# A change to a kernel

A Trainium2 kernel in raw Bass. Each change is traced through the code before it is run; then its result is given, and at the end why.

## The inputs

From the reference program:

~~~python
kernel_name = 'mk_rec_standalone_d1_rec_r8_469b24'
~~~

The reference program's inputs, by name, type and shape:

~~~text
r_dense: float32 [2048, 13]
r_sparse: int32 [2048, 26]
L0_rec_embed_tables: float32 [26, 12500, 32]
L0_rec_att_w_w: float32 [32, 8]
L0_rec_att_w_b: float32 [8]
L0_rec_att_d_w: float32 [8, 1]
L0_rec_att_d_b: float32 [1]
L0_rec_fin_w: float32 [45, 1]
L0_rec_fin_b: float32 [1]
~~~

## The kernel

This version passes the check below. Parts that the changes do not touch are left out, as marked.

~~~python
from contextlib import ExitStack
import concourse.bass as bass
from concourse import mybir
P = 128
G = 4
COL_TILES = 4
PAIRS_C = 4
PAIRS_G = COL_TILES * PAIRS_C
TILE = P // COL_TILES
GROUPS_B = 8
ROWS_G = P // GROUPS_B
PAIRS_B = GROUPS_B * PAIRS_G
RING = 4
HIDDEN = 6
BATCH = 4
ROWS_SP = 32
SP_FIELD = 24
TILES_SP = (1, 2, 2, 2)
PLACED = 2
SP_PLACE = 23
SP_FIRST = 13
LOOK = (3, 9, 15, 19)
CHUNKS = 7
CHUNK_ROWS = 14
PART_ROWS = CHUNKS * CHUNK_ROWS
CHUNK_DT = mybir.dt.float16
PARTS = 2
HALVES = (slice(0, 4), slice(4, 7))
TILE_FIELDS = (1, 2, 4, 5, 6, 8, 9, 10, 11, 13, 14, 16, 18, 20, 22)
ONEHOTS = 3
CHUNK_BLOCKS = 4
CHUNK_FIELDS = {0: 1, 1: 6, 2: 11, 3: 17}
SPLIT_FIELD = {2: 4, 3: 8}
DMA_SCRATCH = 8192
DIRECT_LAST = 21
FIRST_FIELDS = 13
def layout(n_fields, n_dense):
    at, cols = 0, {}
    for name, width in (("offset", n_fields), ("w", TILE), ("fin", GROUPS_B * TILE), ("d", 2 * TILE), ("bias_a", 1),
                        ("bias_s", 1), ("dense_w", n_dense), ("fin_b", 1), ("ident", P),
                        ("look_chunk", CHUNKS), ("look_row", CHUNK_ROWS)):
        cols[name] = slice(at, at + width)
        at += width
    return cols, at
def attention_fm(nc, dense, sparse, tables, params, look_index, sp_index, chunk_numbers, out):
    f32, i32, f32r = mybir.dt.float32, mybir.dt.int32, mybir.dt.float32r
    ALU, ACT, AX = mybir.AluOpType, mybir.ActivationFunctionType, mybir.AxisListType
    B, F = sparse.shape
    assert P * CHUNKS <= 2 ** 11
    V, D = tables.shape[1:]
    N_DENSE = dense.shape[1]
    T = B // P
    QUADS = T // G
    PAIRS = F * (F - 1) // 2
    GROUPS = -(-PAIRS // PAIRS_G)
    BANKS = -(-GROUPS // GROUPS_B)
    FULL = BANKS - 1
    LAST = PAIRS - (GROUPS - 1) * PAIRS_G
    LAST_C = -(-LAST // COL_TILES)
    EARLY_PAIRS = FULL * PAIRS_B
    END_GROUPS = GROUPS - FULL * GROUPS_B
    WIDTH = (GROUPS - 1) * PAIRS_G + LAST_C * COL_TILES
    COPIES = F - 1
    LOOKS = len(LOOK)
    assert P * PART_ROWS >= V and P * PART_ROWS - V <= V and LOOK[-1] < F - 1 and CHUNK_ROWS * D <= PAIRS_C * P
    TILES_Q = LOOKS * G
    TILES = QUADS * TILES_Q
    assert len(TILE_FIELDS) + 1 == TILES_Q and CHUNK_BLOCKS == LOOKS
    def place_of(tile):
        return tile // TILES_Q, tile % TILES_Q // G, tile % G
    def tiles_beside(q, f):
        if f == 0:
            return list(range(G)) if q == 0 else []
        at = G + q * TILES_Q
        fields = TILE_FIELDS + (F,)
        return [at + k for k, beside in enumerate(fields) if beside == f and at + k < TILES]
    for q in range(QUADS):
        for f in TILE_FIELDS:
            for tile in tiles_beside(q, f):
                of, n, g = place_of(tile)
                assert f + 1 < LOOK[n] if of == q else of == q + 1 and LOOK[n] < f
    SHARED_LAST = next(f for f in range(F) if f * (f + 1) // 2 >= (GROUPS_B + 1) * PAIRS_G) - 3
    look_bank, shared_through = [], []
    for q in range(QUADS):
        for f in range(F + 1):
            for tile in tiles_beside(q, f):
                look_bank.append(1 if f <= SHARED_LAST and look_bank and look_bank[-1] == 0 else 0)
        shared_through.append(max(tile for tile in range(len(look_bank)) if look_bank[tile]) + 1)
    def taken_before(tile):
        return max([t + 1 for t in range(tile) if look_bank[t] == look_bank[tile]], default=0)
    def gathers_of(f):
        if f in LOOK:
            return 0
        return G - PLACED if f == SP_FIELD else G
    PLACED_COLS = slice((G - PLACED) * D, G * D)
    assert FIRST_FIELDS <= SP_FIRST < SP_PLACE < SP_FIELD and len(TILES_SP) == QUADS and max(TILES_SP) <= PLACED
    assert SP_FIELD not in LOOK
    assert G * D == P and B % (P * G) == 0 and RING < GROUPS and 1 < END_GROUPS
    pieces = []
    for f in range(F):
        a, end = f * (f - 1) // 2, f * (f + 1) // 2
        while a < end:
            b = min(end, (a // PAIRS_G + 1) * PAIRS_G)
            pieces.append((f, a, b))
            a = b
    PIECES = len(pieces)
    def pieces_before_field(f):
        return sum(1 for piece in pieces if piece[0] < f)
    def pieces_through_group(g):
        return sum(1 for piece in pieces if piece[1] < (g + 1) * PAIRS_G)
    def groups_of(f):
        first, end = f * (f - 1) // 2 // PAIRS_G, f * (f + 1) // 2 // PAIRS_G
        return list(range(first, GROUPS if f == F - 1 else end)) if f else []
    batch_ends = [gr for gr in range(GROUPS) if gr == GROUPS - 1 or
                  gr % BATCH == BATCH - 1 and gr < FULL * GROUPS_B or
                  gr == GROUPS - 4]
    assert groups_of(F - 1) == [GROUPS - 3, GROUPS - 2, GROUPS - 1] and groups_of(F - 2) == [GROUPS - 4]
    BATCHES = len(batch_ends)
    def batches_through_group(gr):
        return 1 + sum(1 for end in batch_ends if end < gr)
    def place(gr):
        return gr % BATCH * 2 + gr % GROUPS_B // BATCH
    EARLY_FIELD = 1 + next(f for f in range(F) if FULL * GROUPS_B in groups_of(f))
    assert EARLY_FIELD < F - 1
    def pairs_c(gr):
        return PAIRS_C if gr < GROUPS - 1 else LAST_C
    def turned_by_dve(q, f):
        return f == F - 1 or q == QUADS - 1 and f >= DIRECT_LAST
    copies = [(q, f) for q in range(QUADS) for f in range(1, F) if not turned_by_dve(q, f)]
    cols, _ = layout(F, N_DENSE)
    ctx = ExitStack()
    with ctx:
        def sb(name, shape, dt=f32):
            return ctx.enter_context(nc.sbuf_tensor(name, shape, dt))
        def psum(name, shape):
            return ctx.enter_context(nc.psum_tensor(name, shape, f32))
        def sem(name):
            return ctx.enter_context(nc.semaphore(name))
        par = sb("par", [P, params.shape[1]])
        ids = sb("ids", [P, T, F], i32)
        clamped = sb("clamped", [P, T, F])
        rows_first = sb("rows_first", [P, G, FIRST_FIELDS], i32)
        rows = sb("rows", [P, T, F], i32)
        emb = sb("emb", [P, F, G * D])
        emb_placed = sb("emb_placed", [P, QUADS, PLACED * D])
        sp_ids = sb("sp_ids", [T, P], i32)
        sp_rows = sb("sp_rows", [T, P], i32)
        look_parts = sb("look_parts", [P, LOOKS, CHUNKS, PARTS, CHUNK_ROWS * D], f32r)
        index = sb("index", [QUADS * LOOKS * G, P], i32)
        index_chunk = sb("index_chunk", [QUADS * LOOKS * G, P], CHUNK_DT)
        spread = sb("spread", [QUADS * LOOKS * G, G], CHUNK_DT)
        chunk_of = sb("chunk_of", [P, CHUNK_BLOCKS, G * P], CHUNK_DT)
        look_id = sb("look_id", [P, LOOKS, T])
# ... lines 154 to 158 left out
        look_masked = sb("look_masked", [P, D, CHUNK_ROWS])
        emb_t = sb("emb_t", [P, COPIES, P])
        ring = sb("ring", [P, RING, PAIRS_C, COL_TILES, P])
        hidden = sb("hidden", [P, HIDDEN, PAIRS_C * P])
        shared = sb("shared", [P, 2 * PAIRS_C * P + 2 * G * WIDTH])
# ... lines 164 to 173 left out
        index_clamped, index_wrap, index_part = (
            final[0:QUADS * LOOKS * G].rearrange("p g e -> p (g e)")[:, G * P + i * P:G * P + (i + 1) * P] for i in range(3))
        sp_clamped, sp_wrap = (score[0:T].rearrange("p g e -> p (g e)")[:, i * P:(i + 1) * P] for i in range(2))
        neg_max = sb("neg_max", [P, G])
        neg_max_early = sb("neg_max_early", [P, G])
# ... lines 179 to 194 left out
        prob = sb("prob", [P, T])
        turned = [psum(f"turned{i}", [P, PAIRS_C, P]) for i in range(2)]
        first = [psum(f"first{i}", [P, PAIRS_C * P]) for i in range(2)]
        sums_s = psum("sums_s", [P, PAIRS_C * P])
        sums_f = psum("sums_f", [P, PAIRS_C * P])
        back = psum("back", [P, PAIRS_C, P])
        back_end = first[1][:].rearrange("p (c b) -> p c b", b=P)
        assert GROUPS % 2 == 1
        looked_own = psum("looked_own", [P, PAIRS_C * P])
        looked_rows = [bank[:, 0:CHUNK_ROWS * D] for bank in (looked_own[:], back[:].rearrange("p c b -> p (c b)"))]
        chunk_first = first[0][:, 0:G * P]
        chunk_here = [turned[i][:, 2, 0:CHUNKS] for i in range(2)]
        ids_first_in = sem("ids_first_in")
        ids_in = sem("ids_in")
        offsets_in = sem("offsets_in")
        par_in = sem("par_in")
        feats_in = sem("feats_in")
        rows_steps = sem("rows_steps")
        rows_first_ready = sem("rows_first_ready")
        rows_ready = sem("rows_ready")
        sp_ids_in = sem("sp_ids_in")
        sp_steps = sem("sp_steps")
        sp_rows_ready = sem("sp_rows_ready")
        sp_gathered = [sem(f"sp_gathered{i}") for i in range(sum(TILES_SP))]
        placed_gathered = sem("placed_gathered")
        placed = sem("placed")
        gathered = [sem(f"gathered{f}") for f in range(F)]
        transposed = sem("transposed")
        turned_made = sem("turned_made")
        look_table_in = [sem(f"look_table_in{n}") for n in range(len(LOOK))]
        look_table_first_in = sem("look_table_first_in")
        look_high_made = [sem(f"look_high_made{n}") for n in range(len(LOOK))]
        look_low_made = [sem(f"look_low_made{n}") for n in range(len(LOOK))]
        spread_made = sem("spread_made")
        chunk_first_spread = sem("chunk_first_spread")
        index_in = sem("index_in")
        index_steps = sem("index_steps")
        index_chunk_made = sem("index_chunk_made")
        chunk_numbers_home = sem("chunk_numbers_home")
        chunk_of_first_in = sem("chunk_of_first_in")
        chunk_of_in = [sem(f"chunk_of_in{i}") for i in range(CHUNK_BLOCKS)]
        chunk_here_made = sem("chunk_here_made")
        look_id_steps = sem("look_id_steps")
        look_mask_made = sem("look_mask_made")
# ... lines 239 to 274 left out
        def scores_in_bank(places):
            return back[:].rearrange("p c (e g j) -> p e g c j", g=G, j=COL_TILES)[:, places]
        def finals_in_bank(places, bank):
            return bank.rearrange("p c (j e g) -> p e g c j", e=GROUPS_B, g=G)[:, places]
        every = slice(0, GROUPS_B)
        end_whole = slice(0, GROUPS_B, 2)
        end_last = slice(place(GROUPS - 1), place(GROUPS - 1) + 1)
        assert END_GROUPS == BATCH + 1
        def pairs_of(tile, gr, n):
            cut = tile[:, :, gr * PAIRS_G:(gr + n) * PAIRS_G]
            return cut.rearrange("p g (e c j) -> p e g c j", c=PAIRS_C, j=COL_TILES)
        def chunk_numbers_of(block, n=1):
            rows = chunk_numbers[block:block + n].rearrange("k x -> (k x)").unsqueeze(0)
            return rows.broadcast_to((P, n * G * P))
        block = ctx.enter_context(nc.Block())
        @block.sync
        def _(sp):
            by_tile = sparse.rearrange("(p t) f -> p t f", t=T)
            sp.dma_start(ids[:, 0:G], by_tile[:, 0:G]).then_inc(ids_first_in, 16)
            sp.dma_start(ids[:, G:], by_tile[:, G:]).then_inc(ids_in, 16)
            sp.dma_start(index[:], look_index).then_inc(index_in, 16)
            sp.dma_start(sp_ids[:], sp_index).then_inc(sp_ids_in, 16)
            stacked = tables.rearrange("f v d -> (f v) d")
            def load_table(n):
                rows_n = stacked[LOOK[n] * V:LOOK[n] * V + P * PART_ROWS].rearrange(
                    "(p c i) d -> p c (i d)", p=P, c=CHUNKS)
                if n == 0:
                    sp.dma_start(raw[n][:, HALVES[0]], rows_n[:, HALVES[0]]).then_inc(look_table_first_in, 16)
                    sp.dma_start(raw[n][:, HALVES[1]], rows_n[:, HALVES[1]]).then_inc(look_table_in[n], 16)
                else:
                    sp.dma_start(raw[n], rows_n).then_inc(look_table_in[n], 16)
            load_table(0)
            load_table(1)
            sp.wait_ge(sp_rows_ready, 1)
            tiles = 0
            for q in range(QUADS):
                for i in range(PLACED - TILES_SP[q], PLACED):
                    t = q * G + G - PLACED + i
                    for p in range(0, P, ROWS_SP):
                        if tiles == 0 and p == P // 4:
                            sp.wait_ge(look_low_made[0], len(HALVES))
                            load_table(2)
                        if tiles == 0 and p == P // 2:
                            sp.wait_ge(linear_steps, 3)
                            sp.wait_ge(look_low_made[1], len(HALVES))
                            load_table(3)
                        _, at = nc.values_load_multi_w_load_instructions(
                            sp_rows[t:t + 1, p:p + ROWS_SP], engines=(mybir.EngineType.SP,), min_val=0,
                            max_val=F * V - 1, skip_runtime_bounds_check_because="rows are clamped to their table")
                        for k in range(ROWS_SP):
                            sp.dma_start(emb_placed[p + k:p + k + 1, q, i * D:(i + 1) * D],
                                         stacked[bass.ds(at[k], 1), :]).then_inc(sp_gathered[tiles], 16)
                    tiles += 1
            sp.wait_ge(prob_done, 1)
            sp.dma_start(out.rearrange("(p t) -> p t", t=T), prob[:]).then_inc(stored, 16)
            sp.wait_ge(stored, 16)
        @block.gpsimd
        def _(pool):
            stacked = tables.rearrange("f v d -> (f v) d")
            pool.wait_ge(rows_first_ready, 1)
            for q in range(QUADS):
                for f in range(F):
                    if q == 0 and f == FIRST_FIELDS:
                        pool.wait_ge(rows_ready, 1)
                    if q == 0 and f == SP_FIRST:
                        for n in range(QUADS):
                            for i in range(PLACED - TILES_SP[n]):
                                t = n * G + G - PLACED + i
                                pool.indirect_dma_start(
                                    emb_placed[:, n, i * D:(i + 1) * D], None, stacked,
                                    bass.IndirectOffsetOnAxis(ap=rows[:, t, SP_FIELD:SP_FIELD + 1], axis=0),
                                ).then_inc(placed_gathered, 16)
                    if q and gathers_of(f):
                        pool.wait_ge(transposed, (q - 1) * F + f + 1)
                    for g in range(gathers_of(f)):
                        if q == 0 and f < FIRST_FIELDS:
                            row, at = rows_first[:, g, f:f + 1], f * V * D
                        else:
                            row, at = rows[:, q * G + g, f:f + 1], 0
                        pool.indirect_dma_start(
                            emb[:, f, g * D:(g + 1) * D], None, stacked, bass.IndirectOffsetOnAxis(ap=row, axis=0),
                            element_offset=at,
                        ).then_inc(gathered[f], 16)
# ... lines 358 to 387 left out
                def beside(f):
                    for tile in tiles_beside(q, f):
                        look_up(tile)
                def first_products(gr):
                    pe.wait_ge(pieces_done, q * PIECES + pieces_through_group(gr))
                    if gr >= 2:
                        pe.wait_ge(relu_done, q * GROUPS + (gr - 1))
                    if gr == 1 and q:
                        pe.wait_ge(final_done, q * BANKS)
                    n = pairs_c(gr)
                    for j in range(COL_TILES):
                        mm = nc.tensor.matmul(first[gr % 2][j * TILE:(j + 1) * TILE, 0:n * P], w,
                                              ring[:, gr % RING, 0:n, j, :], start=True, stop=True)
                    mm.then_inc(first_done, 1)
                def final_products(gr):
                    n, e = gr // GROUPS_B, gr % GROUPS_B
                    if e == 0 and n:
                        pe.wait_ge(second_f_done, q * FULL + n)
                    row = fin[:, place(gr), :]
                    for j in range(COL_TILES):
                        mm = nc.tensor.matmul(sums_f[j * TILE:(j + 1) * TILE, 0:pairs_c(gr) * P], row,
                                              ring[:, gr % RING, 0:pairs_c(gr), j, :], start=e == 0,
                                              stop=e == GROUPS_B - 1 or gr >= GROUPS - 2, skip_group_check=True)
                    mm.then_inc(finals_done, 1)
# ... lines 412 to 437 left out
                def scores_back(n):
                    pe.wait_ge(second_s_done, q * BANKS + (n + 1))
                    if n < FULL:
                        pe.wait_ge(final_done, q * BANKS + (n + 1))
                    for c in range(PAIRS_C):
                        mm = nc.tensor.transpose(back[:, c, :], second_s[:, c * P:(c + 1) * P], ident)
                    mm.then_inc(back_s_done, 1)
# ... lines 445 to 472 left out
        def _(act):
            act.dma_start(par[:, cols["offset"]], params[:, cols["offset"]]).then_inc(offsets_in, 16)
            rest = slice(cols["offset"].stop, params.shape[1])
            act.dma_start(par[:, rest], params[:, rest]).then_inc(par_in, 16)
            act.dma_start(feats[:], dense.rearrange("(p t) n -> p t n", t=T)).then_inc(feats_in, 16)
            act.wait_ge(index_chunk_made, 1)
            act.dma_start(chunk_numbers.rearrange("k (r p) -> (k r) p", p=P), index_chunk[:]
                          ).then_inc(chunk_numbers_home, 16)
            def make_high(n, part):
                act.wait_ge(look_table_first_in if n == 0 and part == 0 else look_table_in[n], 16)
                nc.scalar.activation(look_parts[:, n, HALVES[part], 0, :], raw[n][:, HALVES[part]], ACT.Copy
                                     ).then_inc(look_high_made[n], 1)
            make_high(0, 0)
            make_high(0, 1)
            act.wait_ge(chunk_numbers_home, 16)
            act.dma_start(chunk_of[:, 1:].rearrange("p n b -> p (n b)"), chunk_numbers_of(1, LOOKS - 1)
                          ).then_inc(chunk_of_first_in, 16)
            act.wait_ge(par_in, 16)
            make_high(1, 0)
            make_high(1, 1)
            for q in range(QUADS):
                def relu_group(gr):
                    act.wait_ge(first_done, q * GROUPS + (gr + 1))
                    if gr >= HIDDEN:
                        act.wait_ge(scores_done, q * BATCHES + batches_through_group(gr - HIDDEN))
                    cut = slice(0, pairs_c(gr) * P)
                    nc.scalar.activation(hidden[:, gr % HIDDEN, cut], first[gr % 2][:, cut], ACT.Relu,
                                         bias=par[:, cols["bias_a"]]).then_inc(relu_done, 1)
                def copy_finals(n):
                    act.wait_ge(finals_done, q * GROUPS + (n + 1) * GROUPS_B)
                    if n:
                        act.wait_ge(back_f_done, q * BANKS + n)
                    nc.scalar.activation(second_f[:], sums_f[:], ACT.Copy).then_inc(second_f_done, 1)
                def copy_scores(n):
                    act.wait_ge(scores_done, q * BATCHES + batches_through_group(min((n + 1) * GROUPS_B, GROUPS) - 1))
                    if n:
                        act.wait_ge(back_s_done, q * BANKS + n)
                    nc.scalar.activation(second_s[:], sums_s[:], ACT.Identity,
                                         bias=par[:, cols["bias_s"]]).then_inc(second_s_done, 1)
                def finals_home(n):
                    act.wait_ge(back_f_done, q * BANKS + (n + 1))
                    whole = GROUPS_B if n < FULL else END_GROUPS - 1
                    mv = nc.scalar.activation(pairs_of(final, n * GROUPS_B, whole),
                                              finals_in_bank(every, back[:]) if n < FULL else finals_in_bank(end_whole, back_end), ACT.Copy)
                    if n == FULL:
                        end = final[:, :, (GROUPS - 1) * PAIRS_G:].rearrange("p g (c j) -> p g c j", j=COL_TILES)
                        mv = nc.scalar.activation(end, finals_in_bank(end_last, back_end)[:, 0, :, 0:LAST_C, :], ACT.Copy)
                    mv.then_inc(final_done, 1)
                def scores_home(n):
                    act.wait_ge(back_s_done, q * BANKS + (n + 1))
                    nc.scalar.activation(pairs_of(score, n * GROUPS_B, GROUPS_B), scores_in_bank(every),
                                         ACT.Copy).then_inc(score_done, 1)
                def exponentiate_early():
                    act.wait_ge(early_max_done, q + 1)
                    for g in range(G):
                        nc.scalar.activation(expd[:, g, 0:EARLY_PAIRS], score[:, g, 0:EARLY_PAIRS], ACT.Exp,
                                             bias=neg_max_early[:, g:g + 1],
                                             accum_out=early[:, 0, g:g + 1]).then_inc(early_exp_done, 1)
                def place_rows():
                    act.wait_ge(placed_gathered, (QUADS * PLACED - sum(TILES_SP)) * 16)
                    for i in range(sum(TILES_SP[:q]), sum(TILES_SP[:q + 1])):
                        act.wait_ge(sp_gathered[i], P * 16)
                    nc.scalar.activation(emb[:, SP_FIELD, PLACED_COLS], emb_placed[:, q, :], ACT.Copy
                                         ).then_inc(placed, 1)
                def load_chunks(n):
                    block = (q + 1) * LOOKS + n
                    if block < QUADS * LOOKS:
                        act.wait_ge(onehot_made, (block - LOOKS + 1) * G)
                        act.dma_start(chunk_of[:, n], chunk_numbers_of(block)).then_inc(chunk_of_in[n], 16)
                def copy_turned(f):
                    if (q, f) in copies:
                        act.wait_ge(transposed, q * F + (f + 1))
                        if q or f > 1:
                            act.wait_ge(pieces_done, q * PIECES + pieces_before_field(2 if f == 2 else f - 1))
                        nc.scalar.activation(turned[f % 2][:, 0, :], emb_t[:, f, :], ACT.Copy).then_inc(turned_made, 1)
                copy_turned(1)
                for f in range(1, F):
                    if f == SP_PLACE:
                        place_rows()
                    copy_turned(f + 1)
                    for n in range(LOOKS):
                        if f == CHUNK_FIELDS[n]:
                            load_chunks(n)
                    if q == 0:
                        for n in range(2, LOOKS):
                            for part in range(len(HALVES)):
                                if f == SPLIT_FIELD[n] - 1:
                                    make_high(n, part)
                    done = groups_of(f)
                    for gr in done:
                        relu_group(gr)
                        if gr == done[-1] and f == EARLY_FIELD:
                            exponentiate_early()
                        if gr % GROUPS_B == GROUPS_B - 1:
                            copy_finals(gr // GROUPS_B)
                        if gr and gr % GROUPS_B == 0:
                            finals_home(gr // GROUPS_B - 1)
# ... lines 570 to 572 left out
                finals_home(FULL)
                act.wait_ge(max_done, q + 1)
                for g in range(G):
                    nc.scalar.activation(expd[:, g, EARLY_PAIRS:], score[:, g, EARLY_PAIRS:PAIRS], ACT.Exp,
                                         bias=neg_max[:, g:g + 1],
                                         accum_out=late[:, 0, g:g + 1]).then_inc(late_exp_done, 1)
                    if g == 1:
                        act.wait_ge(rise_done, q + 1)
                        nc.scalar.activation(fade[:], rise[:], ACT.Exp).then_inc(fade_done, 1)
            act.wait_ge(logit_done, 1)
            nc.scalar.activation(decay[:], logit[:], ACT.Exp, scale=-1.0).then_inc(decay_done, 1)
        @block.vector
        def _(dve):
            dve.wait_ge(ids_first_in, 16)
            nc.vector.tensor_scalar(clamped[:, 0:G, 0:FIRST_FIELDS], ids[:, 0:G, 0:FIRST_FIELDS], float(-V), float(V - 1),
                                    ALU.max, ALU.min).then_inc(rows_steps, 1)
            dve.wait_ge(rows_steps, 1)
            nc.vector.tensor_scalar(wrap[:, 0:G, 0:FIRST_FIELDS], clamped[:, 0:G, 0:FIRST_FIELDS], 0.0, float(V),
                                    ALU.is_lt, ALU.mult).then_inc(rows_steps, 1)
            dve.wait_ge(rows_steps, 2)
            nc.vector.tensor_tensor(rows_first[:], clamped[:, 0:G, 0:FIRST_FIELDS], wrap[:, 0:G, 0:FIRST_FIELDS], ALU.add
                                    ).then_inc(rows_first_ready, 1)
            dve.wait_ge(par_in, 16)
            nc.vector.tensor_copy(spread[:], par[0:QUADS * LOOKS * G, cols["ident"]][:, 0:G]).then_inc(spread_made, 1)
            dve.wait_ge(index_in, 16)
            nc.vector.tensor_scalar(index_clamped[:], index[:], float(-V), float(V - 1), ALU.max, ALU.min
                                    ).then_inc(index_steps, 1)
            dve.wait_ge(index_steps, 1)
            nc.vector.tensor_scalar(index_wrap[:], index_clamped[:], 0.0, float(V), ALU.is_lt, ALU.mult
                                    ).then_inc(index_steps, 1)
            dve.wait_ge(index_steps, 2)
            nc.vector.scalar_tensor_tensor(index_part[:], index_clamped[:], -0.5 * (CHUNK_ROWS - 1), index_wrap[:],
                                           ALU.add, ALU.add).then_inc(index_steps, 1)
            dve.wait_ge(index_steps, 3)
            nc.vector.tensor_scalar(index_wrap[:], index_part[:], 1.0 / CHUNK_ROWS, 2.0 ** 23, ALU.mult, ALU.add
                                    ).then_inc(index_steps, 1)
            dve.wait_ge(index_steps, 4)
            nc.vector.tensor_scalar(index_chunk[:], index_wrap[:], -2.0 ** 23, None, ALU.add
                                    ).then_inc(index_chunk_made, 1)
            dve.wait_ge(par_in, 16)
            dve.wait_ge(sp_ids_in, 16)
            nc.vector.tensor_scalar(sp_clamped[:], sp_ids[:], float(-V), float(V - 1), ALU.max, ALU.min
                                    ).then_inc(sp_steps, 1)
            dve.wait_ge(sp_steps, 1)
            nc.vector.tensor_scalar(sp_wrap[:], sp_clamped[:], 0.0, float(V), ALU.is_lt, ALU.mult).then_inc(sp_steps, 1)
            dve.wait_ge(sp_steps, 2)
            nc.vector.scalar_tensor_tensor(sp_rows[:], sp_clamped[:], float(SP_FIELD * V), sp_wrap[:], ALU.add, ALU.add
                                           ).then_inc(sp_rows_ready, 1)
            def make_onehot(tile, f):
                of, n, g = place_of(tile)
                numbers, here = chunk_of[:, n, g * P:(g + 1) * P], chunk_here[f % 2]
                if of == 0 and n == 0:
                    dve.wait_ge(chunk_first_spread, 1)
                    numbers, here = chunk_first[:, g * P:(g + 1) * P], par[:, cols["look_chunk"]]
                elif of == 0:
                    dve.wait_ge(chunk_of_first_in, 16)
                else:
                    dve.wait_ge(chunk_of_in[n], of * 16)
                if tile >= ONEHOTS:
                    dve.wait_ge(looked, tile - ONEHOTS + 1)
                shape = (P, CHUNKS, P)
                nc.vector.tensor_tensor(onehot[:, tile % ONEHOTS], numbers.unsqueeze(1).broadcast_to(shape),
                                        here.unsqueeze(2).broadcast_to(shape), ALU.is_equal).then_inc(onehot_made, 1)
            def make_low(n, part):
                dve.wait_ge(look_high_made[n], part + 1)
                nc.vector.tensor_tensor(look_parts[:, n, HALVES[part], 1, :], raw[n][:, HALVES[part]],
                                        look_parts[:, n, HALVES[part], 0, :], ALU.subtract).then_inc(look_low_made[n], 1)
# ... lines 640 to 643 left out
            make_onehot(2, 0)
            dve.wait_ge(rows_first_ready, 1)
            dve.wait_ge(ids_in, 16)
            nc.vector.tensor_scalar(clamped[:], ids[:], float(-V), float(V - 1), ALU.max, ALU.min).then_inc(rows_steps, 1)
            dve.wait_ge(rows_steps, 3)
            nc.vector.tensor_scalar(wrap, clamped[:], 0.0, float(V), ALU.is_lt, ALU.mult).then_inc(rows_steps, 1)
            dve.wait_ge(offsets_in, 16)
            offset = par[:, cols["offset"]].unsqueeze(1).broadcast_to((P, T, F))
            nc.vector.tensor_tensor(moved, clamped[:], offset, ALU.add).then_inc(rows_steps, 1)
            dve.wait_ge(rows_steps, 5)
            nc.vector.tensor_tensor(rows[:], moved, wrap, ALU.add).then_inc(rows_ready, 1)
            dve.wait_ge(rows_ready, 1)
            for n, f in enumerate(LOOK):
                made = n * 4
                nc.vector.tensor_tensor(look_id[:, n, :], clamped[:, :, f], wrap[:, :, f], ALU.add
                                        ).then_inc(look_id_steps, 1)
                dve.wait_ge(look_id_steps, made + 1)
                nc.vector.tensor_scalar(look_part[:, n, :], look_id[:, n, :], 1.0 / CHUNK_ROWS,
                                        -0.5 * (CHUNK_ROWS - 1) / CHUNK_ROWS, ALU.mult, ALU.add
                                        ).then_inc(look_id_steps, 1)
                dve.wait_ge(look_id_steps, made + 2)
                nc.vector.tensor_scalar(look_chunk[:, n, :], look_part[:, n, :], 2.0 ** 23, -2.0 ** 23,
                                        ALU.add, ALU.add).then_inc(look_id_steps, 1)
                dve.wait_ge(look_id_steps, made + 3)
                nc.vector.scalar_tensor_tensor(look_i[:, n, :], look_chunk[:, n, :], float(-CHUNK_ROWS),
                                               look_id[:, n, :], ALU.mult, ALU.add).then_inc(look_id_steps, 1)
            dve.wait_ge(look_id_steps, 4 * LOOKS)
            rows_of = par[:, cols["look_row"]].unsqueeze(1).broadcast_to((P, LOOKS * T, CHUNK_ROWS))
            i_of = look_i[:].rearrange("p n t -> p (n t)").unsqueeze(2).broadcast_to((P, LOOKS * T, CHUNK_ROWS))
            nc.vector.tensor_tensor(look_mask[:].rearrange("p n t i -> p (n t) i"), rows_of, i_of, ALU.is_equal
                                    ).then_inc(look_mask_made, 1)
            for here in chunk_here:
                nc.vector.tensor_copy(here, par[:, cols["look_chunk"]]).then_inc(chunk_here_made, 1)
            dve.wait_ge(look_mask_made, 1)
            dve.wait_ge(chunk_here_made, 2)
            dve.wait_ge(feats_in, 16)
            dense_w = par[:, cols["dense_w"]].unsqueeze(1).broadcast_to((P, T, N_DENSE))
            nc.vector.tensor_tensor(feats_w[:], feats[:], dense_w, ALU.mult).then_inc(linear_steps, 1)
            dve.wait_ge(linear_steps, 1)
            nc.vector.tensor_reduce(linear[:], feats_w[:], AX.X, ALU.add).then_inc(linear_steps, 1)
            dve.wait_ge(linear_steps, 2)
            nc.vector.tensor_scalar(linear_b[:], linear[:], par[:, cols["fin_b"]], None, ALU.add).then_inc(linear_steps, 1)
            for q in range(QUADS):
                def turn_field(f):
                    if f in LOOK:
                        dve.wait_ge(look_summed, q * TILES_Q + (LOOK.index(f) + 1) * G)
                    if gathers_of(f):
                        dve.wait_ge(gathered[f], (q + 1) * (16 * gathers_of(f)))
                    if f == SP_FIELD:
                        dve.wait_ge(placed, q + 1)
                    if turned_by_dve(q, f):
                        dve.wait_ge(pieces_done, q * PIECES + pieces_before_field(f - 1))
                        tr = nc.vector.transpose(turned[f % 2][:, 0, :], emb[:, f, :])
                    if f < COPIES:
                        tr = nc.vector.transpose(emb_t[:, f, :], emb[:, f, :])
                    tr.then_inc(transposed, 1)
                def take_looked(tile):
                    of, n, g = place_of(tile)
                    dve.wait_ge(looked, tile + 1)
                    if tile:
                        dve.wait_ge(look_summed, tile)
                    mask = look_mask[:, n, of * G + g:of * G + g + 1, :].broadcast_to((P, D, CHUNK_ROWS))
                    nc.vector.tensor_tensor(look_masked[:], looked_rows[look_bank[tile]].rearrange("p (i d) -> p d i", d=D), mask,
                                            ALU.mult).then_inc(look_masked_done, 1)
                    dve.wait_ge(look_masked_done, tile + 1)
                    nc.vector.tensor_reduce(emb[:, LOOK[n], g * D:(g + 1) * D], look_masked[:], AX.X, ALU.add
                                            ).then_inc(look_summed, 1)
                def pair_products(f, a, b):
                    gr, at = a // PAIRS_G, a % PAIRS_G
                    i = a - f * (f - 1) // 2
                    n = b - a
                    if q == 0 and at == 0 and gr in raw_group.values():
                        dve.wait_ge(look_low_made[max(n for n in raw_group if raw_group[n] == gr)], len(HALVES))
                    if at == 0 and gr >= RING:
                        dve.wait_ge(finals_done, q * GROUPS + (gr - RING + 1))
                    slot = ring[:, gr % RING].rearrange("p c j b -> p (c j) b")
                    nc.vector.tensor_tensor(slot[:, at:at + n, :], emb_t[:, i:i + n, :],
                                            turned[f % 2][:, 0, :].unsqueeze(1).broadcast_to((P, n, P)),
                                            ALU.mult).then_inc(pieces_done, 1)
                end_tile = G + (q + 1) * TILES_Q
                made_at_end = [G + q * TILES_Q, G + q * TILES_Q + 1] if q else []
                if q == 0:
                    for tile in tiles_beside(q, 0)[:-1]:
                        take_looked(tile)
                        if tile == 0:
                            for part in range(len(HALVES)):
                                make_low(1, part)
                        if tile < 2:
# ... lines 732 to 734 left out
                for f in range(F):
                    if q == 0:
                        for n in range(2, LOOKS):
                            for part in range(len(HALVES)):
                                if f == SPLIT_FIELD[n]:
                                    make_low(n, part)
# ... lines 741 to 782 left out
                dve.wait_ge(late_max_done, q + 1)
                nc.vector.tensor_tensor(neg_max[:], neg_max_early[:], neg_max_late[:], ALU.min).then_inc(max_done, 1)
                dve.wait_ge(max_done, q + 1)
                nc.vector.tensor_tensor(rise[:], neg_max[:], neg_max_early[:], ALU.subtract).then_inc(rise_done, 1)
# ... lines 787 to 789 left out
                for g in range(G):
                    dve.wait_ge(late_exp_done, q * G + (g + 1))
                    if g == G - 1:
                        dve.wait_ge(faded_done, q + 1)
                        nc.vector.tensor_tensor(total[:, 0], faded[:, 0], late[:, 0], ALU.add).then_inc(total_done, 1)
                    nc.vector.tensor_tensor_reduce(
                        out=expd[:, g, EARLY_PAIRS:], in0=expd[:, g, EARLY_PAIRS:],
                        in1=final[:, g, EARLY_PAIRS:PAIRS], scale=1.0, scalar=0.0, op0=ALU.mult, op1=ALU.add,
                        accum_out=late[:, 1, g:g + 1]).then_inc(late_num_done, 1)
                    if g == 1:
                        dve.wait_ge(fade_done, q + 1)
                        dve.wait_ge(early_num_done, (q + 1) * G)
                        nc.vector.tensor_tensor(faded[:], early[:], fade[:].unsqueeze(1).broadcast_to((P, 2, G)),
                                                ALU.mult).then_inc(faded_done, 1)
                dve.wait_ge(total_done, q * 2 + 1)
                nc.vector.reciprocal(inv[:], total[:, 0]).then_inc(inv_done, 1)
                dve.wait_ge(late_num_done, (q + 1) * G)
                nc.vector.tensor_tensor(total[:, 1], faded[:, 1], late[:, 1], ALU.add).then_inc(total_done, 1)
                dve.wait_ge(total_done, (q + 1) * 2)
                dve.wait_ge(inv_done, q + 1)
                nc.vector.tensor_tensor(pooled[:, q * G:(q + 1) * G], total[:, 1], inv[:], ALU.mult).then_inc(pooled_done, 1)
            dve.wait_ge(pooled_done, QUADS)
            dve.wait_ge(linear_steps, 3)
            nc.vector.tensor_tensor(logit[:], pooled[:], linear_b[:], ALU.add).then_inc(logit_done, 1)
            dve.wait_ge(decay_done, 1)
            nc.vector.tensor_scalar(decay1[:], decay[:], 1.0, None, ALU.add).then_inc(decay1_done, 1)
            dve.wait_ge(decay1_done, 1)
            nc.vector.reciprocal(prob[:], decay1[:]).then_inc(prob_done, 1)
def lay_out_params(att_w, att_b, att_d, att_d_b, fin_w, fin_b, n_fields, vocab):
    import numpy as np
    D, H = att_w.shape
# ... lines 821 to 846 left out
def kernel(r_dense, r_sparse, L0_rec_embed_tables, L0_rec_att_w_w, L0_rec_att_w_b, L0_rec_att_d_w,
# ... lines 848 to 866 left out
    args = [nc.dram_tensor(name, a.shape, mybir.dt.from_np(a.dtype), kind="ExternalInput").ap()
            for name, a in arrays.items()]
    chunk_numbers = nc.dram_tensor("chunk_numbers", (arrays["dense"].shape[0] // (P * G) * len(LOOK), G * P),
                                   CHUNK_DT, kind="Internal").ap()
    out = nc.dram_tensor("out", (arrays["dense"].shape[0],), mybir.dt.float32, kind="ExternalOutput").ap()
# ... lines 872 to 874 left out
~~~

## The check

Each version is built for the chip and then run in the instruction-level simulator with its race detector on. The run must end, and the outputs must be finite and agree with the reference within bounds. A version can fail by a data race, a semaphore race, a deadlock, NaN or inf, wrong values, a read of memory that it has not written, or a refusal by the build. The simulator fills memory that was never written with NaN and refuses most reads of bytes that still belong to an earlier tile.

## Change 1, to the kernel above

~~~diff
--- before.py
+++ after.py
@@ -17,7 +17,6 @@
 SP_FIELD = 24
 TILES_SP = (1, 2, 2, 2)
 PLACED = 2
-SP_PLACE = 23
 SP_FIRST = 13
 LOOK = (3, 9, 15, 19)
 CHUNKS = 7
@@ -93,7 +92,7 @@
             return 0
         return G - PLACED if f == SP_FIELD else G
     PLACED_COLS = slice((G - PLACED) * D, G * D)
-    assert FIRST_FIELDS <= SP_FIRST < SP_PLACE < SP_FIELD and len(TILES_SP) == QUADS and max(TILES_SP) <= PLACED
+    assert FIRST_FIELDS <= SP_FIRST < SP_FIELD < F - 1 and len(TILES_SP) == QUADS and max(TILES_SP) <= PLACED
     assert SP_FIELD not in LOOK
     assert G * D == P and B % (P * G) == 0 and RING < GROUPS and 1 < END_GROUPS
     pieces = []
@@ -217,7 +216,6 @@
         sp_rows_ready = sem("sp_rows_ready")
         sp_gathered = [sem(f"sp_gathered{i}") for i in range(sum(TILES_SP))]
         placed_gathered = sem("placed_gathered")
-        placed = sem("placed")
         gathered = [sem(f"gathered{f}") for f in range(F)]
         transposed = sem("transposed")
         turned_made = sem("turned_made")
@@ -292,8 +290,8 @@
             by_tile = sparse.rearrange("(p t) f -> p t f", t=T)
             sp.dma_start(ids[:, 0:G], by_tile[:, 0:G]).then_inc(ids_first_in, 16)
             sp.dma_start(ids[:, G:], by_tile[:, G:]).then_inc(ids_in, 16)
+            sp.dma_start(sp_ids[:], sp_index).then_inc(sp_ids_in, 16)
             sp.dma_start(index[:], look_index).then_inc(index_in, 16)
-            sp.dma_start(sp_ids[:], sp_index).then_inc(sp_ids_in, 16)
             stacked = tables.rearrange("f v d -> (f v) d")
             def load_table(n):
                 rows_n = stacked[LOOK[n] * V:LOOK[n] * V + P * PART_ROWS].rearrange(
@@ -528,12 +526,6 @@
                         nc.scalar.activation(expd[:, g, 0:EARLY_PAIRS], score[:, g, 0:EARLY_PAIRS], ACT.Exp,
                                              bias=neg_max_early[:, g:g + 1],
                                              accum_out=early[:, 0, g:g + 1]).then_inc(early_exp_done, 1)
-                def place_rows():
-                    act.wait_ge(placed_gathered, (QUADS * PLACED - sum(TILES_SP)) * 16)
-                    for i in range(sum(TILES_SP[:q]), sum(TILES_SP[:q + 1])):
-                        act.wait_ge(sp_gathered[i], P * 16)
-                    nc.scalar.activation(emb[:, SP_FIELD, PLACED_COLS], emb_placed[:, q, :], ACT.Copy
-                                         ).then_inc(placed, 1)
                 def load_chunks(n):
                     block = (q + 1) * LOOKS + n
                     if block < QUADS * LOOKS:
@@ -547,8 +539,6 @@
                         nc.scalar.activation(turned[f % 2][:, 0, :], emb_t[:, f, :], ACT.Copy).then_inc(turned_made, 1)
                 copy_turned(1)
                 for f in range(1, F):
-                    if f == SP_PLACE:
-                        place_rows()
                     copy_turned(f + 1)
                     for n in range(LOOKS):
                         if f == CHUNK_FIELDS[n]:
@@ -592,6 +582,15 @@
             dve.wait_ge(rows_steps, 2)
             nc.vector.tensor_tensor(rows_first[:], clamped[:, 0:G, 0:FIRST_FIELDS], wrap[:, 0:G, 0:FIRST_FIELDS], ALU.add
                                     ).then_inc(rows_first_ready, 1)
+            dve.wait_ge(sp_ids_in, 16)
+            dve.wait_ge(rows_first_ready, 1)
+            nc.vector.tensor_scalar(sp_clamped[:], sp_ids[:], float(-V), float(V - 1), ALU.max, ALU.min
+                                    ).then_inc(sp_steps, 1)
+            dve.wait_ge(sp_steps, 1)
+            nc.vector.tensor_scalar(sp_wrap[:], sp_clamped[:], 0.0, float(V), ALU.is_lt, ALU.mult).then_inc(sp_steps, 1)
+            dve.wait_ge(sp_steps, 2)
+            nc.vector.scalar_tensor_tensor(sp_rows[:], sp_clamped[:], float(SP_FIELD * V), sp_wrap[:], ALU.add, ALU.add
+                                           ).then_inc(sp_rows_ready, 1)
             dve.wait_ge(par_in, 16)
             nc.vector.tensor_copy(spread[:], par[0:QUADS * LOOKS * G, cols["ident"]][:, 0:G]).then_inc(spread_made, 1)
             dve.wait_ge(index_in, 16)
@@ -610,14 +609,6 @@
             nc.vector.tensor_scalar(index_chunk[:], index_wrap[:], -2.0 ** 23, None, ALU.add
                                     ).then_inc(index_chunk_made, 1)
             dve.wait_ge(par_in, 16)
-            dve.wait_ge(sp_ids_in, 16)
-            nc.vector.tensor_scalar(sp_clamped[:], sp_ids[:], float(-V), float(V - 1), ALU.max, ALU.min
-                                    ).then_inc(sp_steps, 1)
-            dve.wait_ge(sp_steps, 1)
-            nc.vector.tensor_scalar(sp_wrap[:], sp_clamped[:], 0.0, float(V), ALU.is_lt, ALU.mult).then_inc(sp_steps, 1)
-            dve.wait_ge(sp_steps, 2)
-            nc.vector.scalar_tensor_tensor(sp_rows[:], sp_clamped[:], float(SP_FIELD * V), sp_wrap[:], ALU.add, ALU.add
-                                           ).then_inc(sp_rows_ready, 1)
             def make_onehot(tile, f):
                 of, n, g = place_of(tile)
                 numbers, here = chunk_of[:, n, g * P:(g + 1) * P], chunk_here[f % 2]
@@ -689,13 +680,20 @@
                         dve.wait_ge(look_summed, q * TILES_Q + (LOOK.index(f) + 1) * G)
                     if gathers_of(f):
                         dve.wait_ge(gathered[f], (q + 1) * (16 * gathers_of(f)))
+                    halves = [(slice(0, P), emb[:, f, :])]
                     if f == SP_FIELD:
-                        dve.wait_ge(placed, q + 1)
+                        halves = [(slice(0, PLACED_COLS.start), emb[:, f, 0:PLACED_COLS.start]),
+                                  (PLACED_COLS, emb_placed[:, q, :])]
+                        dve.wait_ge(placed_gathered, (QUADS * PLACED - sum(TILES_SP)) * 16)
+                        for i in range(sum(TILES_SP[:q]), sum(TILES_SP[:q + 1])):
+                            dve.wait_ge(sp_gathered[i], P * 16)
                     if turned_by_dve(q, f):
                         dve.wait_ge(pieces_done, q * PIECES + pieces_before_field(f - 1))
-                        tr = nc.vector.transpose(turned[f % 2][:, 0, :], emb[:, f, :])
+                        for at, rows_here in halves:
+                            tr = nc.vector.transpose(turned[f % 2][:, 0, at], rows_here)
                     if f < COPIES:
-                        tr = nc.vector.transpose(emb_t[:, f, :], emb[:, f, :])
+                        for at, rows_here in halves:
+                            tr = nc.vector.transpose(emb_t[:, f, at], rows_here)
                     tr.then_inc(transposed, 1)
                 def take_looked(tile):
                     of, n, g = place_of(tile)
~~~

### Trace

1. The diff, in order.
   - Constant `SP_PLACE` is removed.
   - The assert becomes `FIRST_FIELDS <= SP_FIRST < SP_FIELD < F - 1`.
   - Semaphore `placed` is removed.
   - On sync, the `sp_ids` load goes ahead of the `index` load.
   - On scalar, `place_rows` (a copy of `emb_placed[:, q, :]` into `emb[:, SP_FIELD, PLACED_COLS]`) and its call at f = 23 are removed.
   - On vector, the three `sp_clamped`, `sp_wrap`, `sp_rows` instructions move ahead of the `spread` and index work, with a new wait on `rows_first_ready`.
   - In `turn_field`, field 24 takes the gather waits directly and is transposed in two column halves, from `emb` and from `emb_placed`. The targets are `emb_t` and, in the last quad, PSUM `turned[0]`.

2. Constants. `groups_of(F - 1)` must be the last three groups. With F = 26, field 25 starts at pair 300, so its first group is 18. PAIRS = 325 gives GROUPS = 21, so the list is 18, 19, 20, as asserted. Then 13 <= 13 < 24 < 25 holds. `G * D == P` gives D = 32, so `PLACED_COLS` is 64:128. `len(TILES_SP) == QUADS` gives 4 quads and T = 16.

3. Do the halves match in shape? `emb[:, 24, 0:64]` is [128, 64], and so is `emb_t[:, 24, 0:64]`. `emb_placed[:, q, :]` is [128, 2 * 32] = [128, 64] and goes to columns 64:128. For every other field `halves` is one entry, `slice(0, P)`, giving the former [128, 128] instruction. The shapes agree.

4. Does splitting a transpose by columns keep the values? This would fail if the instruction moved column blocks to other partitions. The Trainium skill's VectorE page says the DVE cannot span 32×32 blocks: it produces a grid of independently transposed blocks. Element (32a + r, 32g + d) goes to (32a + d, 32g + r), so column block g stays column block g. Cutting at column 64 cuts between blocks 1 and 2, so two calls write what one wrote. The layout of samples around that is fixed by `kernel`, partly left out, and is not changed by the diff.

5. Are the second half's sources the same bytes as before? The removed copy wrote `emb_placed[:, q, 0:64]` into `emb[:, 24, 64:128]` in order. Column i * 32 of `emb_placed` holds tile q * 4 + 2 + i. The second half now reads these bytes directly, in fp32 on both sides. `emb[:, 24, 64:128]` now has no writer, so its readers matter: for field 24 `turn_field` reads only 0:64, and no other printed line reads that slice. No NaN arrives there.

6. Who writes `emb_placed`, and is each write waited for?
   - Gpsimd at q = 0, f = 13 gathers n = 0, i = 0 only, since TILES_SP is (1, 2, 2, 2). That is one DMA and 16 increments. The wait is `(4 * 2 - 7) * 16` = 16, the full count.
   - Sync, q = 0: i = 1, semaphore 0, 128 row DMAs of 16. The vector wait covers range(0, 1) with 128 * 16 = 2048, the total.
   - q = 1: semaphores 1 and 2, waited over range(1, 3). q = 3: semaphores 5 and 6, range(5, 7).
   
   Each wait asks for everything its semaphore ever receives, so no partial completion can satisfy it. Each quad has its own slice of `emb_placed`, so no later DMA overwrites bytes being read.

7. Can vector waiting on these gathers lock up? Sync needs `sp_rows_ready`, made near the start of vector. Inside tile 0 it needs `look_low_made[0]`, `look_low_made[1]` and `linear_steps` 3. The linear steps are before the quad loop, and `make_low(1, part)` is issued beside tile 0 in quad 0, before the field loop. Low part 0's call is in lines left out but not moved. All are before `turn_field(24)`. Gpsimd reaches f = 13 after waiting only for `rows_first_ready` and `rows_ready`. Scalar no longer stands between these gathers and vector. The dependencies run one way.

8. Does one increment cover two or more transposes? `tr.then_inc(transposed, 1)` is on the last. For q < 3, f = 24 there are two instructions into `emb_t`. For q = 3, `turned_by_dve` is true as 24 >= 21, so there are four: two into `turned[0]`, two into `emb_t`. The Trainium skill describes VectorE as strict FIFO, and all four are on it in order; the last completes after the others. The count stays one per field, so `transposed` is still q * 26 + f + 1 after field f, as scalar's `copy_turned` and gpsimd expect.

9. Did `placed` also order something else? Three reuses depended on waits here.
   - The next gather into `emb[:, 24, 0:64]` waits for `transposed` at `(q - 1) * F + 25`, raised after the reads.
   - Rewriting `emb_t[:, 24]` in the next quad follows the previous quad's products on the same queue, and vector has meanwhile waited for later increments of its own, such as `max_done` and `total_done`.
   - The direct write of `turned[0]` in quad 3 still has the `pieces_done` wait for `pieces_before_field(23)`, so field 22's products are done.
   
   Scalar's copies into `turned` for f below 21 were consumed by earlier products. The ordering remains.

10. The moved sp block. `sp_clamped` and `sp_wrap` lie in `score[0:16]`, columns 0:256. `wrap` is a view in lines left out and might share that storage; its last early read is the `rows_first` add. The new `dve.wait_ge(rows_first_ready, 1)` comes before the first write, so that read is done. Inputs: `sp_ids` is covered by `sp_ids_in` 16. The intermediate waits `sp_steps` 1 and 2 moved along.

11. What follows the moved block? `spread` goes to its own buffer, and the index scratch is in `final`, not `score`. A later write over the sp scratch (`wrap`, `moved`, or a table load) comes after `index_steps` 1 to 4, which complete later than the `sp_rows` add. For sync, `load_table(2)` and `load_table(3)` come after its `sp_rows_ready` wait. The early loads of `raw[0]` and `raw[1]` had no printed wait ordering them against the old position, so the move loses none. The old place keeps a `par_in` wait that is already met.

12. The swapped loads on sync use separate semaphores, `sp_ids_in` and `index_in`, each with one DMA of 16. No wait relies on their relative order.

13. Operand legality: fp32 transposes with 64 columns, a multiple of 32, all starting at partition 0. PSUM columns 64:128 of `turned[0]` are in the bank the old instruction wrote, with a 4-byte dtype. Vector reads SBUF there.

14. Weighing. The riskiest new access is the read of `emb_placed[:, q, :]` by the vector transpose. It is closed by `dve.wait_ge(sp_gathered[i], P * 16)` and the `placed_gathered` wait. The early scratch write in `score` is closed by the `rows_first_ready` wait. What remains uncertain is views in left-out lines and the block behaviour in step 4, which the Trainium skill supports. The expected result is a pass.

Verdict before the run: it passes the check (chance of passing: 88 in 100).

### Result

The version passed the check. It also gave the right result on a Trainium2 chip.

## Why change 1 passed

A near version failed with a data race:

~~~text
RaceCondition: Single-core race (core 0)
WRITE(shared) without proper synchronization with prior op READ(shared) which is DVE instruction #3, but this WRITE is only synchronized with DVE instructions through #2.
Prior Instruction I-10339 : DVE TensorTensor wait:S[rows_steps]>=2 out=[dt.int32@rows_first_set:[[52, 128], [1, 52]]] in=[dt.float32@clamped_set:[[416, 128], [26, 4], [1, 13]], dt.float32@shared_set+1024:[[3648, 128], [26, 4], [1, 13]]] op=AluOpType.add  update:S[rows_first_ready]++1
[cut]
~~~

From that version to this one:

~~~diff
--- before.py
+++ after.py
@@ -584,4 +584,5 @@
                                     ).then_inc(rows_first_ready, 1)
             dve.wait_ge(sp_ids_in, 16)
+            dve.wait_ge(rows_first_ready, 1)
             nc.vector.tensor_scalar(sp_clamped[:], sp_ids[:], float(-V), float(V - 1), ALU.max, ALU.min
                                     ).then_inc(sp_steps, 1)
~~~

The easiest place to break is the moved sp block. `sp_clamped` and `sp_wrap` are views of `score`. Just before them the `rows_first` add reads `wrap`, which the message places in the buffer `shared` at +1024.

In the old position, index work and its waits on `index_steps` lay between that read and the first sp write. Vector instructions after the add had signalled completion there. In the new position the last vector semaphore waited on is `rows_steps` at 2, which covers only the clamp and the wrap, instructions #1 and #2. `sp_ids_in` says nothing about vector.

The near version lacked `dve.wait_ge(rows_first_ready, 1)`. Its message names the add as DVE instruction #3 and says the write is synchronized only through #2. The write is likely the `sp_clamped` one, since the shown part does not name it. The added wait asks for the add's own increment. The Trainium skill says a vector same-engine read-after-write needs a semaphore; that the write-after-read here needs one is the checker's message.

The direct read of `emb_placed[:, q, :]` holds too: `placed_gathered` is waited to 16 and each `sp_gathered[i]` to 2048, their full totals. The cut at column 64 falls between 32-wide transpose blocks.

The trace in hindsight. The forecast was right. Step 10 decided it: it suspected that `wrap` shares storage with the sp scratch and closed this with the wait on `rows_first_ready`, which the near version's message confirms. Step 10 had the overlap only as a possibility, because the lines defining `wrap` are left out; the message settles that `wrap` lies in `shared`. Step 11 rested on left-out views of `raw`, and its remark that no printed wait ordered the early table loads against the old position is thin support; the pass shows no fault there. Step 4's block argument is borne out by the right result on the chip.

To carry over. When a block that writes scratch views moves earlier on the same vector queue, find the last reader of those bytes and check that a wait reaches that reader's own increment or that of a later vector instruction, not only the increments of the instructions before it, or that an explicit drain comes between.
